# A change to a kernel

A Trainium2 kernel in raw Bass. Each change is traced through the code before it is run; then its result is given, and at the end why.

## The inputs

The reference program's inputs, by name, type and shape:

~~~text
x: float32 [50000, 128]
src: int32 [25000]
dst: int32 [25000]
edge_attr_128: float32 [25000, 128]
edge_type_1001: int32 [25000]
edge_weight: float32 [25000]
L0_gnn_W_self: float32 [2, 128, 128]
L0_gnn_b_self: float32 [2, 128]
L0_gnn_W_neigh: float32 [2, 128, 128]
L0_gnn_b_neigh: float32 [2, 128]
L0_gnn_layer_bias: float32 [2, 128]
L0_gnn_W_agg: float32 [128, 128]
L0_gnn_b_agg: float32 [128]
L1_gnn_W_lin: float32 [128, 128]
L1_gnn_b_lin: float32 [128]
L1_gnn_W_msg: float32 [128, 128]
L1_gnn_b_msg: float32 [128]
L1_gnn_W_upd: float32 [256, 128]
L1_gnn_b_upd: float32 [128]
L2_gnn_W1: float32 [256, 256]
L2_gnn_b1: float32 [256]
L2_gnn_ln_g: float32 [256]
L2_gnn_ln_b: float32 [256]
L2_gnn_W2: float32 [256, 128]
L2_gnn_b2: float32 [128]
L3_gnn_rel_emb: float32 [1001, 128]
L3_gnn_W1: float32 [128, 128]
L3_gnn_W2: float32 [128, 128]
L3_gnn_ln1_g: float32 [128]
L3_gnn_ln1_b: float32 [128]
L3_gnn_ln2_g: float32 [128]
L3_gnn_ln2_b: float32 [128]
~~~

## The kernel

This version passes the check below. Parts that the changes do not touch are left out, as marked.

~~~python
from contextlib import ExitStack
import concourse.bass as bass
from concourse import mybir
F32 = mybir.dt.float32
F16 = mybir.dt.float16
BF16 = mybir.dt.bfloat16
I32 = mybir.dt.int32
U16 = mybir.dt.uint16
ALU = mybir.AluOpType
ACT = mybir.ActivationFunctionType
AX_X = mybir.AxisListType.X
PE_ENGINE = mybir.EngineType.PE
ACT_ENGINE = mybir.EngineType.Activation
POOL_ENGINE = mybir.EngineType.Pool
P = 128
# ... lines 16 to 20 left out
K = 4
# ... lines 22 to 25 left out
TILES = -(-E // P)
FULL_PARTS = E // TILES
REST = E - FULL_PARTS * TILES
BATCHES = TILES // K
# ... lines 30 to 34 left out
RING = 16
# ... lines 36 to 38 left out
NEED = 104 - RING
EVAC = 4
ROW_RING = 8
FIELDS = 8
RECORD = {"dst": FIELDS + D, "src": FIELDS}
# ... lines 44 to 48 left out
def pipeline(engine, n, unroll, stages, tail=1):
# ... lines 50 to 55 left out
    def step(j, u):
        for item in stages:
            if item is SETTLE:
                engine.drain()
# ... lines 60 to 68 left out
    with engine.Fori(first // body, end // body) as j:
# ... lines 70 to 75 left out
def program(nc, t, out):
    ctx = ExitStack()
    with ctx:
        def sb(name, shape, dt=F32):
            return ctx.enter_context(nc.sbuf_tensor(name, shape, dt))
        def sem(name):
            return ctx.enter_context(nc.semaphore(name))
# ... lines 83 to 85 left out
        sum_d = {n: dram(f"sums_{n}", (GROUPS * P, ROWS)) for n in ("l0a", "l0b", "l1", "l2", "l3a", "l3b")}
        rec_d = {n: dram(f"records_by_{n}", (P * TILES, width), I32) for n, width in RECORD.items()}
        inv_d = {n: dram(f"inverse_{n}", (GROUPS * 3, ROWS), BF16) for n in ("l0", "l1", "l3")}
# ... lines 89 to 130 left out
        record = sb("record", [P, TILES, FIELDS], I32)
        place = {"src": sb("place_src", [P, TILES], I32)}
        sorted_by = {"dst": sb("sorted_by_dst", [P, TILES, FIELDS], I32)}
        node_at = {n: sb(f"node_at_{n}", [P, STEPS]) for n in ("dst", "src")}
        link3 = sb("link3", [3 * K + 3, 8, P], BF16)
        step_tab = {n: sb(f"step_tab_{n}", [1, FOURS, 2 * K], I32) for n in ("dst", "src")}
        wait_tab = {n: sb(f"wait_tab_{n}", [1, FOURS, 2], I32) for n in ("dst", "src")}
        group_tab = {n: sb(f"group_tab_{n}", [1, 104], I32) for n in ("dst", "src")}
        ring_tab = {n: sb(f"ring_tab_{n}", [1, 56], I32) for n in ("dst", "src")}
        group_at = {"src": sb("group_at_src", [P, STEPS + 3])}
        pick0 = {"src": sb("pick0_src", [P, STEPS])}
        pick1 = {"src": sb("pick1_src", [TILES - P, STEPS])}
        early = -(-nc.sbuf_base // 64) * 64
        sorted_by["src"] = sb("sorted_by_src", [P, TILES, FIELDS], I32)
# ... lines 145 to 148 left out
        class Arena:
            def __init__(self, at):
                self.at = at
            def __call__(self, name, shape, dt=F32):
# ... lines 153 to 155 left out
                held = nc.alloc_sbuf_tensor_at(name, shape, dt, offset=self.at)
                self.at += -(-size // 64) * 64
                return held
        front = Arena(base)
        total_row = {n: front(f"total_row_{n}", [1, GROUPS]) for n in ("dst", "src")}
        total_col = {n: front(f"total_col_{n}", [GROUPS, 1]) for n in ("dst", "src")}
# ... lines 162 to 169 left out
        place["dst"] = front("place_dst", [P, TILES], I32)
        group_at["dst"] = front("group_at_dst", [P, STEPS + 3])
        pick0["dst"] = front("pick0_dst", [P, STEPS])
        pick1["dst"] = front("pick1_dst", [TILES - P, STEPS])
# ... lines 174 to 202 left out
        low_f = {n: front(f"low_{n}", [P, TILES]) for n in ("dst", "src")}
        member = front("member", [P, TILES, GROUPS], BF16)
        pause = front("pause", [P, 100])
        row = front("row", [P, ROW_RING, K, FIELDS + D], I32)
# ... lines 207 to 216 left out
        parts = {n: front(f"parts_{n}", [GROUPS, 3, ROWS], BF16) for n in ("l0", "l1", "l3")}
        class Window:
            def __init__(self, name, at, hits, evacs, pair):
                held = Arena(at)
                self.hits, self.evacs, self.pair = hits, evacs, pair
                self.hit = held(f"hit{name}", [P, hits, ROWS], BF16)
                self.got = [held(f"got{name}{n}", [P, RING, D]) for n in range(1 + pair)]
                self.rest = [held(f"rest{name}{n}", [P, RING, D]) for n in range(1 + pair)]
                self.tail = [held(f"tail{name}{n}", [P, RING, 2 * D], BF16) for n in range(1 + pair)]
                self.evac = [held(f"evac{name}{n}", [P, evacs, ROWS]) for n in range(1 + pair)]
                self.got_hi = [buf[:, :, :].bitcast(BF16) for buf in self.got]
                self.rest_hi = [buf[:, :, :].bitcast(BF16) for buf in self.rest]
                self.hit_at, self.evac_at, self.end = at, held.at - (1 + pair) * evacs * ROWS * 4, held.at
            def free_below(self, end):
                first, last = (base - self.hit_at) // (2 * ROWS), -(-(end - self.hit_at) // (2 * ROWS))
                return 1 + max(i for i in range(STEPS) if first <= i % self.hits < last)
# ... lines 233 to 279 left out
        s_relst = sem("s_relst")
# ... lines 281 to 294 left out
        s_parts = sem("s_parts")
        s_partst = sem("s_partst")
        s_scat = [sem(f"s_scat{b}") for b in range(4)]
        s_row = [sem(f"s_row{b}") for b in range(ROW_RING)]
        s_scattered = sem("s_scattered")
        s_sorted = sem("s_sorted")
        s_tab1 = sem("s_tab1")
        s_tab2 = sem("s_tab2")
# ... lines 303 to 308 stand in the diff
        pool_step = sem("pool_step")
        sp_step = sem("sp_step")
        class Count:
            def __init__(self, semaphore, base):
                self.sem, self.base = semaphore, base
            def __call__(self, n):
                return self.sem, self.base + n
        WINDOWS = {"l0a": ("dst", SRC, t["x"], "weight"), "l0b": ("dst", SRC, x1_d, "weight"),
                   "l1": ("src", DST, xa_d, "plain"),
                   "l3a": ("dst", SRC, xc_d, "rel"), "l3b": ("dst", SRC, x5_d, "rel")}
        BUFFERS = {name: paired if name == "l0a" else single for name in WINDOWS}
        def edge_totals(name):
            w = BUFFERS[name]
            rel_loads = 16 * (WINDOWS[name][3] == "rel")
            made = {"hit": STEPS, "msg": BATCHES, "zero": GROUPS, "step": STEPS, "out": GROUPS * (1 + w.pair), "free": BATCHES * w.pair,
                    "refl": BATCHES * (rel_loads > 0)}
            for b in range(4):
                made[f"got{b}"] = 64 * len(range(b, BATCHES, 4))
                made[f"rel{b}"] = rel_loads * len(range(b, BATCHES, 4))
                made[f"pair{b}"] = 16 * w.pair * len(range(b, BATCHES, 4))
            for b in range(w.evacs):
                made[f"st{b}"] = 16 * (1 + w.pair) * len(range(b, GROUPS, w.evacs))
# ... lines 331 to 357 left out
                    handles[key], reached[key] = sem(key), 0
                made[name] = Count(handles[key], reached[key])
                reached[key] += total
            return made
        edge_s = {name: counts("e", edge_totals(name)) for name in WINDOWS}
        node_s = {phase: counts("n", node_totals(phase)) for phase in PHASES}
        ENGINES = 5
# ... lines 365 to 371 stand in the diff
            if group is not None:
                engine.wait_ge(*s[f"st{group % w.evacs}"](16 * (1 + w.pair) * (group // w.evacs + 1)))
                return
            for slot in range(w.evacs):
                engine.wait_ge(*s[f"st{slot}"](16 * (1 + w.pair) * len(range(slot, GROUPS, w.evacs))))
        def groups_out(engine, phase, groups):
            engine.wait_ge(*edge_s[FEEDS[phase]]["out"]((1 + BUFFERS[FEEDS[phase]].pair) * groups))
        def stores_done(engine, phase):
            for slot in range(4):
                engine.wait_ge(*node_s[phase][f"st{slot}"](16 * len(range(slot, GROUPS, 4))))
# ... lines 382 to 403 left out
        SORTS = ("dst", "src")
# ... lines 405 to 408 left out
        def attr_parts(b):
            v, full, k = t["edge_attr_128"], FULL_PARTS * TILES, b * K
            held = row[:, b % ROW_RING, :, FIELDS:FIELDS + D].bitcast(F32)
            whole = v[0:full, :].rearrange("(p k) d -> p k d", k=TILES)
            parts = [(held[lo:hi, :, :], whole[lo:hi, k:k + K, :]) for lo, hi in ((0, P - 16), (P - 16, FULL_PARTS))]
            if k + K <= REST:
                parts.append((held[FULL_PARTS:FULL_PARTS + 1, :, :], v[full + k:full + k + K, :].rearrange("(a k) d -> a k d", a=1)))
# ... lines 416 to 424 stand in the diff
            def held(semaphore, value):
                sp.wait_ge(semaphore, value)
                sp.sem_inc(sp_step, 1)
            sp.wait_ge(s_cdve, 1)
            for part, ap in edge_parts("dst", dst_i):
                sp.dma_start(part, ap).then_inc(s_dst, 16)
            sp.wait_ge(s_cdve, 2)
            for tile, ap in small_loads:
                sp.dma_start(tile[tuple(slice(None) for _ in tile.shape)], ap).then_inc(s_win, 16)
            sp.wait_ge(s_bpart, 1)
            for i in range(3):
                sp.dma_start(bias3[i:i + 1, :], bparts[0:1, i, :]).then_inc(s_brow, 16)
            for i in range(3):
                for k in range(K):
                    sp.dma_start(bmsg_k[K * i + k:K * i + k + 1, k * D:(k + 1) * D], bparts[0:1, i, BMSG:BMSG + D]).then_inc(s_brow, 16)
                    sp.dma_start(bmsg_k[3 * K + i:3 * K + i + 1, k * D:(k + 1) * D], bparts[0:1, i, BUPD:BUPD + D]).then_inc(s_brow, 16)
            sp.wait_ge(s_relok, 1)
            sp.dma_start(rel_d.rearrange("(p r) d -> p r d", r=11), rel_in[:, :, :]).then_inc(s_relst, 16)
            def rows_by_group(name):
                return inv_d[name].rearrange("(g a) n -> g a n", a=3)
            for at, name in enumerate(("l0", "l3", "l1")):
                sp.wait_ge(s_parts, at + 1)
                sp.dma_start(rows_by_group(name), parts[name][:, :, :]).then_inc(s_partst, 16)
# ... lines 448 to 456 stand in the diff
                if WINDOWS[name][3] == "rel":
                    for b in range(BATCHES):
                        if b >= 4:
                            sp.wait_ge(*s["refl"](b - 3))
                        sp.dma_start(rel[:, b % 4, :, :], rel_edge_d[:, b * K:(b + 1) * K, :]).then_inc(s[f"rel{b % 4}"].sem, 16)
                if BUFFERS[name].pair:
                    attr = rec_d["dst"].rearrange("(p k) f -> p k f", p=P)
                    for b in range(BATCHES):
                        if b >= 4:
                            sp.wait_ge(*s["free"](b - 3))
                        at = b * K % RING
                        sp.dma_start(paired.got[1][:, at:at + K, :].bitcast(I32), attr[:, b * K:b * K + K, FIELDS:FIELDS + D])\
                          .then_inc(s[f"pair{b % 4}"].sem, 16)
                if name == "l0b":
                    reload(sp, "src")
            def nodes(phase, front, front_free, late, ready, dest, lag):
                s = node_s[phase]
                sp.wait_ge(*edge_s[FEEDS[phase]]["step"](BUFFERS[FEEDS[phase]].free_below(loaded_to)))
                def fetch_rows(buf, table):
                    def fetch(i, slot, semaphore):
                        p = LAST_NODES if table.shape[0] == N and isinstance(i, int) and i == GROUPS - 1 else P
                        sp.dma_start(buf[0:p, slot, :, :], table[bass.ds(i * ROWS, p * K), :].rearrange("(p k) d -> p k d", k=K))\
                          .then_inc(semaphore, 16)
                    return fetch
                def fetch_block(buf, table, count):
                    def fetch(i, slot, semaphore):
                        sp.dma_start(buf[0:count, slot, :], table[bass.ds(i * count, count), :]).then_inc(semaphore, 16)
# ... lines 484 to 486 left out
                def load(i, q, slot):
                    if later(i, 8):
                        for f in front_free:
                            held(*s[f](i - 7))
                    if isinstance(i, int) and i < 8:
                        sums_stored(sp, phase, i)
                    elif isinstance(i, int) and i == 8:
                        sums_stored(sp, phase)
                    for kind, buf, table in front:
                        KINDS[kind](buf, table)(i, slot, s[f"in{slot}"].sem)
                def late_load(kind, buf, table, name, free):
                    def stage(i, q, slot):
                        if later(i, 4):
                            held(*s[free](i - 3))
                        KINDS[kind](buf, table)(i, slot % 4, s[f"{name}{slot % 4}"].sem)
                    return stage
                def store(i, q, slot):
                    held(*s[ready](i + 1))
                    p = LAST_NODES if dest is out and isinstance(i, int) and i == GROUPS - 1 else P
                    sp.dma_start(dest[bass.ds(i * ROWS, p * K), :].rearrange("(p k) d -> p k d", k=K),
                                 xout[0:p, slot % 4, :, :]).then_inc(s[f"st{slot % 4}"].sem, 16)
# ... lines 508 to 526 stand in the diff
        def _(pool):
            def held(semaphore, value):
                pool.wait_ge(semaphore, value)
                pool.sem_inc(pool_step, 1)
            pool.memset(ident[:, :], 0.0)
            pool.memset(neg_half[:, :], -0.5)
            pool.memset(pos_half[:, :], 0.5)
            pool.memset(below_p[:, :], 0.0)
# ... lines 535 to 548 left out
            def scatter(name, rows):
                n = SORTS.index(name)
                for b in range(BATCHES):
                    if b >= 4:
                        held(s_scat[b % 4], base_of(n, b % 4) + 64 * (b // 4))
                    of = rows(b)
                    for k in range(b * K, b * K + K):
                        pool.indirect_dma_start(out=rec_d[name], out_offset=bass.IndirectOffsetOnAxis(ap=place[name][:, k:k + 1], axis=0),
                                                in_=of(k), in_offset=None)\
                            .then_inc(s_scat[b % 4], 16)
                for b in range(4):
                    held(s_scat[b], base_of(n + 1, b))
                pool.sem_inc(s_scattered, 1)
            def as_placed(b):
                if b % 7 == 0:
                    held(s_place, b // 7 + 1)
# ... lines 565 to 567 left out
                held(s_row[b % ROW_RING], rows_in(b))
                return lambda k: row[:, b % ROW_RING, k % K, :]
            def as_turned(b):
                if b == 0:
                    held(s_place, 14)
                held(*node_s["d0"]["tx"](2 * b + 1))
                return lambda k: record[:, k, :]
            def base_of(n, b):
                return n * 64 * len(range(b, BATCHES, 4))
            pool.wait_ge(s_rel_in, 16)
            pool.tensor_tensor(rel_sq[:, :, :], rel_in[:, :, :], rel_in[:, :, :], ALU.mult).then_inc(s_relsq, 1)
# ... lines 579 to 585 stand in the diff
                by, field, table, kind = WINDOWS[name]
                for b in range(BATCHES):
                    if b >= 4:
                        j = b - 4
                        if j % 4 == 0:
                            _, free = nc.values_load_multi_w_load_instructions(
                                ring_tab[by][0:1, j:j + 4], engines=[POOL_ENGINE], min_val=1, max_val=STEPS + 1,
                                skip_runtime_bounds_check_because=IN_RANGE)
# ... lines 594 to 599 stand in the diff
                            .then_inc(s[f"got{b % 4}"].sem, 16)
            def add_x(i, q, slot):
                s = node_s["d1"]
                held(*s["xT"](i + 1))
                held(*s[f"in{slot}"](48 * (q + 1)))
                pool.tensor_tensor(sums[:, slot, :], sums[:, slot, :], xT[:, slot % 4, :], ALU.add).then_inc(s["add"].sem, 1)
            def join(i, q, slot):
                s = node_s["d1"]
                held(*s["act"](i + 1))
                if later(i, 2):
                    held(*s["y"](i - 1))
                pool.tensor_tensor(x2T[:, slot % 2, :], above[:, slot % 2, :], below[:, slot % 2, :], ALU.subtract)\
                    .then_inc(s["x2"].sem, 1)
            def scale(phase, layer):
                s = node_s[phase]
                def stage(i, q, slot):
                    held(*s["unit"](i + 1))
# ... lines 617 to 619 left out
            def power(phase, n, ready, done):
                s = node_s[phase]
                def stage(i, q, slot):
                    held(*s[ready](i + 1))
# ... lines 624 to 626 left out
                    held(*s[f"root{n}"](i + 1))
# ... lines 628 to 630 left out
            def rel_rows(half):
                b = half // 2
                if half % 2 == 0 and b >= 4:
                    held(rel_put[b % 4], 16 * (b // 4))
                for k in range(2 * (half % 2), 2 * (half % 2) + 2):
                    pool.indirect_dma_start(out=rel_get[:, b % 4, k, :], out_offset=None, in_=rel_d,
                                            in_offset=bass.IndirectOffsetOnAxis(ap=sorted_by["dst"][:, b * K + k, TYPE:TYPE + 1], axis=0))\
                        .then_inc(rel_got[b % 4], 16)
            def rel_store(b):
                held(rel_got[b % 4], 64 * (b // 4 + 1))
                pool.dma_start(rel_edge_d[:, b * K:(b + 1) * K, :], rel_get[:, b % 4, :, :]).then_inc(rel_put[b % 4], 16)
            def d2():
# ... lines 643 to 649 left out
                        g = i - behind
                        if 0 <= g < GROUPS:
                            root(g, g // 8, g % 8)
                    if i % 2 and 4 <= i < GROUPS + 4:
                        rel_store(i // 2 - 2)
                for b in range(4):
                    held(rel_put[b], 16 * len(range(b, BATCHES, 4)))
# ... lines 657 to 671 stand in the diff
        def _(dve):
            dve.memset(dst_i[:, :], int(NO_NODE))
            dve.memset(src_i[:, :], int(NO_NODE))
            dve.memset(type_i[:, :], 0)
            dve.memset(weight[:, :], 0.0)
            dve.drain().then_inc(s_cdve, 1)
            dve.memset(bias3[:, :], 0.0)
# ... lines 679 to 688 left out
            def members(name, nodes):
# ... lines 690 to 695 left out
                for c in range(4):
                    k = slice(c * BATCHES, (c + 1) * BATCHES)
                    dve.tensor_tensor(member[:, k, :],
                                      iota_t[:, 0:GROUPS].rearrange("p (a b) -> p a b", a=1).to_broadcast([P, BATCHES, GROUPS]),
                                      bin_f[:, k].rearrange("p (k a) -> p k a", a=1).to_broadcast([P, BATCHES, GROUPS]), ALU.is_equal)\
# ... lines 701 to 717 left out
            def places(name):
# ... lines 719 to 726 left out
                dve.sem_inc(s_summed, 1)
# ... lines 728 to 730 left out
                for i in range(BATCHES):
                    j = i % CHUNKS
                    if i >= 2:
                        dve.wait_ge(s_moved, BATCHES * n + i - ((1, 3)[j] if j < 2 else 2) + 1)
# ... lines 735 to 766 left out
            def in_parts(name, plus, least):
# ... lines 768 to 777 left out
                dve.tensor_tensor(parts[name][:, 2, :], remain[:, :], parts[name][:, 1, :], ALU.subtract).then_inc(s_parts, 1)
                dve.drain()
            def step_tables(name):
# ... lines 781 to 793 left out
                dve.tensor_scalar(past_ring[:, 0:BATCHES], iota_t[0:GROUPS, K - 1:K - 1 + TILES:K], end_col[:, 0:1], None, ALU.is_ge)
# ... lines 795 to 799 left out
                dve.tensor_tensor(ring_tab[name][:, 0:BATCHES], ps[0:1, 7, STEPS + 3:STEPS + 3 + BATCHES], iota_t[0:1, K:K + TILES:K], ALU.add)
# ... lines 801 to 810 left out
                dve.tensor_scalar(wait_tab[name][:, :, 1], tab_i[:, 1, K - 1:STEPS + 3:K], 1, GROUPS, ALU.add, ALU.min)
                dve.drain()
                dve.tensor_scalar(wait_tab[name][:, :, 0], tab_i[:, 3, K - 1:STEPS + 3:K], 1, BATCHES, ALU.add, ALU.min)
                dve.tensor_copy(step_tab[name][:, :, 0:K], tab_i[:, 2, :].rearrange("a (q j) -> a q j", j=K))
                dve.tensor_scalar(tab_i[:, 0, :], tab_i[:, 1, :], BANKS - 1, None, ALU.bitwise_and)
                dve.drain()
                dve.tensor_copy(step_tab[name][:, :, K:2 * K], tab_i[:, 0, :].rearrange("a (q j) -> a q j", j=K))
# ... lines 818 to 824 stand in the diff
                dve.tensor_copy(keys_t1[:, :], ps[0:TILES - P, 6, P:2 * P])
                dve.drain().then_inc(s_tab3, 1)
            def nodes_of_steps(name):
                n = SORTS.index(name)
                dve.wait_ge(s_tab5, n + 1)
                dve.scalar_tensor_tensor(out=node_at[name][:, :], in0=group_at[name][:, 0:STEPS], scalar=-float(ROWS), in1=ps[:, 7, 0:STEPS],
                                         op0=ALU.mult, op1=ALU.add)
                dve.drain()
            dve.wait_ge(s_dst, 32)
            members("dst", dst_i)
# ... lines 835 to 837 left out
            places("dst")
# ... lines 839 to 846 left out
            step_tables("dst")
# ... lines 848 to 875 left out
               .then_inc(s_relok, 1)
            lows("dst")
            in_parts("l0", 1.0, 1.0)
            in_parts("l3", 0.0, 1.0)
            members("src", src_i)
            places("src")
            step_tables("src")
# ... lines 883 to 891 stand in the diff
                by, field, table, kind = WINDOWS[name]
                w = BUFFERS[name]
                hit, got, HITS = w.hit, w.got[0], w.hits
                made = [0]
                def hits(upto):
                    for i in range(made[0], min(upto, STEPS)):
                        if i >= HITS:
                            dve.wait_ge(*s["step"](i - HITS + 1))
                        dve.tensor_scalar(hit[:, i % HITS, :], node_of[:, :], node_at[by][:, i:i + 1], None, ALU.is_equal)\
                           .then_inc(s["hit"].sem, 1)
                    made[0] = max(made[0], min(upto, STEPS))
                def four(buf, b):
# ... lines 904 to 911 stand in the diff
                                          sorted_by[by][:, b * K:b * K + K, WEIGHT:WEIGHT + 1].bitcast(F32).to_broadcast([P, K, D]), ALU.mult)
                        dve.drain()
                    if kind == "rel":
                        dve.wait_ge(*s[f"rel{b % 4}"](16 * (b // 4 + 1)))
                        for k in range(K):
                            dve.tensor_tensor_reduce(out=prod[:, k, :], in0=got[:, (b * K + k) % RING, :], in1=rel[:, b % 4, k, :], scale=-2.0,
                                                     scalar=0.0, op0=ALU.mult, op1=ALU.add, accum_out=dot4[:, b % 2, k:k + 1])
# ... lines 919 to 923 left out
                        last.then_inc(s["refl"].sem, 1)
                        dve.drain()
                    if w.pair:
                        dve.wait_ge(*s[f"pair{b % 4}"](16 * (b // 4 + 1)))
                    for n in range(1 + w.pair):
                        dve.tensor_tensor(four(w.rest[n], b), four(w.got[n], b), upper(w.got_hi[n], b), ALU.subtract)
                    dve.drain()
# ... lines 931 to 937 stand in the diff
            def row_stats(*items, behind=1):
                def rows(n, buf, given):
                    def stage(i, q, slot):
                        for there in given:
                            dve.wait_ge(*there(i + 1))
                        for k in range(K):
                            dve.bn_stats(stat[:, n, k, :], buf[:, slot % buf.shape[1], k, :])
# ... lines 945 to 991 left out
            def d1():
# ... lines 993 to 1000 left out
                nodes_of_steps("src")
# ... lines 1002 to 1038 left out
                    if not layer:
                        dve.tensor_tensor(a, a, b3[:, layer:layer + 1, :].to_broadcast([P, K, D]), ALU.add).then_inc(s["norm"].sem, 1)
                        return
                    dve.wait_ge(*s["shifted"](i + 1))
                    dve.tensor_tensor(a, a, rows_of(6 + slot % 2), ALU.add).then_inc(s["res2"].sem, 1)
                pipeline(dve, GROUPS, 8, [(average(s, 4, None, 2), 3), (add_beta, 9)] +
                         row_stats((5, 0, products_d3, s["var"], s["mm"]), *([(9, 2, aff, s["o2"])] if layer else []), behind=0))
# ... lines 1046 to 1060 stand in the diff
            act.wait_ge(s_cdve, 1)
            for name, tile in (("src", src_i), ("edge_type_1001", type_i), ("edge_weight", weight)):
                for part, ap in edge_parts(name, tile):
                    act.dma_start(part, ap).then_inc(s_eload, 16)
            act.dma_start(rel_in[:, :, :], t["L3_gnn_rel_emb"].rearrange("(p r) d -> p r d", r=11)).then_inc(s_rel_in, 16)
            for b in range(BATCHES):
                if b >= ROW_RING:
                    act.wait_ge(s_scat[b % 4], 64 * (b // 4 - 1))
                if b == 0:
                    act.wait_ge(s_record, 1)
                for part, ap in attr_parts(b):
                    act.dma_start(part, ap).then_inc(s_row[b % ROW_RING], 16)
# ... lines 1073 to 1080 stand in the diff
                by = WINDOWS[name][0]
                w = BUFFERS[name]
                halves = ((0, sum_d[name]), (1, sum_d["l2"]))[0:1 + w.pair]
                def clear(g):
                    for h, _ in halves:
# ... lines 1086 to 1091 stand in the diff
                    if g % 4 == 0:
                        _, done = nc.values_load_multi_w_load_instructions(
                            group_tab[by][0:1, g:g + 4], engines=[ACT_ENGINE], min_val=1, max_val=STEPS,
                            skip_runtime_bounds_check_because=IN_RANGE)
                    if g >= w.evacs:
                        act.wait_ge(*s[f"st{slot}"](16 * len(halves) * (g // w.evacs)))
                    act.wait_ge(s["step"].sem, done[g % 4] & 511)
                    for h, _ in halves:
                        act.activation(w.evac[h][:, slot, :], ps[:, BANKS * h + g % BANKS, :], ACT.Copy).then_inc(s["out"].sem, 1)
                    act.wait_ge(*s["out"](len(halves) * (g + 1)))
                    if g + BANKS < GROUPS:
                        clear(g)
                    for h, dest in halves:
                        act.dma_start(dest[g * P:(g + 1) * P, :], w.evac[h][:, slot, :]).then_inc(s[f"st{slot}"].sem, 16)
# ... lines 1106 to 1165 left out
                def relu(i, q, slot):
                    act.wait_ge(*s["norm"](i + 1))
                    if later(i, 4):
                        act.wait_ge(*s[f"st{slot % 4}"](16 * (2 * q + slot // 4)))
                    act.activation(xout[:, slot % 4, :, :], aff[:, slot, :, :], ACT.Relu).then_inc(s["act"].sem, 1)
                pipeline(act, GROUPS, 8, [(norm("d3b", xout, "norm", None, aff, 2, "rstd2"), 11) if layer else (relu, 10),
                                          (norm(phase, aff, "unit", "norm" if layer else "act", products_d3), 7)])
# ... lines 1173 to 1187 stand in the diff
            def four_members(name, chunk):
                return member[:, bass.ds(chunk * K, K), :].rearrange("p k b -> p (k b)")
            def over_four(ap):
                return ap.rearrange("p (a b) -> p a b", a=1).to_broadcast([ap.shape[0], K, GROUPS])
            def moved(name):
                n = SORTS.index(name)
                for i in range(BATCHES):
                    pe.wait_ge(s_member, 4 * n + K * i // BATCHES + 1)
                    if (K * i + K - 1) // BATCHES > K * i // BATCHES:
                        pe.wait_ge(s_member, 4 * n + (K * i + K - 1) // BATCHES + 1)
                    h = i % CHUNKS % 2
                    last = pe.matmul(ps[:, 2 + h, 0:K * GROUPS], ident_bf[:, :], four_members(name, i), start=(i < 2),
                                     stop=(i >= BATCHES - 2), skip_group_check=True)
# ... lines 1201 to 1216 left out
                for i in range(BATCHES):
                    pe.wait_ge(s_spot, BATCHES * n + i + 1)
# ... lines 1219 to 1226 left out
            def counted(name):
                n = SORTS.index(name)
                if n:
                    pe.wait_ge(s_parts, 2)
# ... lines 1231 to 1240 left out
                pe.sem_inc(s_counted, 1)
            def keys_of_tiles(name):
                n = SORTS.index(name)
                pe.wait_ge(s_tab3, 2 * n + 1)
                pe.transpose(ps[:, 6, 0:P], keys_s[:, 0:P], ident[:, :])
                pe.transpose(ps[0:TILES - P, 6, P:2 * P], keys_s[:, P:TILES], ident[:, :]).then_inc(s_tab4, 1)
            def nodes_of_steps(name):
                n = SORTS.index(name)
                pe.wait_ge(s_tab3, 2 * n + 2)
                pe.matmul(ps[:, 7, 0:STEPS], keys_t0[:, :], pick0[name][:, :], start=True, stop=False)
                pe.matmul(ps[:, 7, 0:STEPS], keys_t1[:, :], pick1[name][:, :], start=False, stop=True).then_inc(s_tab5, 1)
            pe.wait_ge(s_cdve, 3)
            moved("dst")
            step_tables("dst")
            pe.wait_ge(s_win, 16 * len(small_loads))
            pe.matmul(ps[:, 0, 0:D], w_linT[:, :], w_upd[:, 0, :], start=True, stop=True, skip_group_check=True)
            pe.matmul(ps[:, 0, D:2 * D], w_msgT[:, :], w_upd[:, 1, :], start=True, stop=True, skip_group_check=True)
            pe.matmul(ps[0:1, 0, 2 * D:3 * D], b_lin[:, :], w_upd[:, 0, :], start=True, stop=True, skip_group_check=True)
            pe.matmul(ps[0:1, 0, 3 * D:4 * D], b_msg[:, :], w_upd[:, 1, :], start=True, stop=True, skip_group_check=True).then_inc(s_comb, 1)
            counted("dst")
            moved("src")
            step_tables("src")
            counted("src")
# ... lines 1264 to 1270 stand in the diff
                by = WINDOWS[name][0]
                def numbers(table, q, lo, hi):
                    return nc.values_load_multi_w_load_instructions(
                        table[by][0:1, q, lo:hi], engines=[PE_ENGINE], min_val=0, max_val=TILES,
                        skip_runtime_bounds_check_because=IN_RANGE)[1]
                def waits_of(q):
                    return nc.values_load_multi_w_load_instructions(
                        wait_tab[by][0:1, q:q + 2, :].rearrange("a q f -> a (q f)"), engines=[PE_ENGINE], min_val=0, max_val=TILES,
                        skip_runtime_bounds_check_because=IN_RANGE)[1]
                w = BUFFERS[name]
                def products(i, slot, bank):
                    slot = nc.s_assert_within(slot, 0, RING - 1, skip_runtime_bounds_check_because=IN_RANGE)
                    bank = nc.s_assert_within(bank, 0, BANKS - 1, skip_runtime_bounds_check_because=IN_RANGE)
                    for h in range(1 + w.pair):
                        into = ps[:, BANKS * h:BANKS * h + BANKS, :][:, bass.ds(bank, 1), :].rearrange("p a n -> p (a n)")
                        for part in (w.got_hi[h][:, bass.ds(slot, 1), 1:2 * D:2], w.rest_hi[h][:, bass.ds(slot, 1), 1:2 * D:2],
                                     w.tail[h][:, bass.ds(slot, 1), 0:D]):
                            last = pe.matmul(into, part.rearrange("p a d -> p (a d)"), w.hit[:, i % w.hits, :], start=False, stop=False,
                                             skip_group_check=True)
                    last.then_inc(s["step"].sem, 1)
                waits = waits_of(0)
                of = numbers(step_tab, 0, 0, 2 * K)
                for q in range(FOURS):
                    ready, clear = waits[2 * (q % 2):2 * (q % 2) + 2]
                    pe.wait_ge(*s["hit"](min(K * q + K, STEPS)))
                    pe.wait_ge(s["msg"].sem, ready & 63)
                    pe.wait_ge(s["zero"].sem, clear & 127)
                    for j in range(min(K, STEPS - K * q)):
                        products(K * q + j, of[j], of[K + j])
                    if q + 1 < FOURS:
                        of = numbers(step_tab, q + 1, 0, 2 * K)
                        if q % 2:
                            waits = waits_of(q + 1)
                if name == "l0b":
                    keys_of_tiles("src")
# ... lines 1306 to 1327 left out
            def bias(bank, lo, n, width):
                pe.matmul(ps[:, bank, 0:ROWS], ones_bf[:, :],
                          bias3[:, lo:lo + width].rearrange("p (a d) -> p a d", a=1).to_broadcast([P, n, width]),
# ... lines 1331 to 1347 left out
            def d1():
# ... lines 1349 to 1369 left out
                nodes_of_steps("src")
# ... lines 1371 to 1457 left out
                    if later(i, 2):
                        pe.wait_ge(*s["res2"](i - 1))
                    b = 6 + slot % 2
                    bias(b, BLN, K, D)
                    pe.matmul(ps[:, b, :], ident[:, :], xres[:, slot % 4, :, :].rearrange("p k d -> p (k d)"), start=False, stop=True,
                              skip_group_check=True).then_inc(s["shifted"].sem, 1)
                pipeline(pe, GROUPS, 8, ([(shifted, 8)] if layer else []) + [(products, 4), (spread(s, 4, 2), 2)])
# ... lines 1465 to 1479 stand in the diff
    import numpy as _np
    import concourse.bacc as _bacc
    from concourse import mybir as _mybir
    from concourse.bass_utils import run_bass_kernel_spmd as _run
    nc = _bacc.Bacc("TRN2", target_bir_lowering=False, num_devices=1)
    arrays, tensors = {}, {}
    for name, value in inputs.items():
# ... lines 1487 to 1496 left out
~~~

## The check

Each version is built for the chip and then run in the instruction-level simulator with its race detector on. The run must end, and the outputs must be finite and agree with the reference within bounds. A version can fail by a data race, a semaphore race, a deadlock, NaN or inf, wrong values, a read of memory that it has not written, or a refusal by the build. The simulator fills memory that was never written with NaN and refuses most reads of bytes that still belong to an earlier tile.

## Change 1, to the kernel above

~~~diff
--- before.py
+++ after.py
@@ -303,6 +303,7 @@
         s_tab3 = sem("s_tab3")
         s_tab4 = sem("s_tab4")
         s_tab5 = sem("s_tab5")
+        s_nodes = sem("s_nodes")
         s_stage = sem("s_stage")
         rel_got = [sem(f"rel_got{b}") for b in range(4)]
         rel_put = [sem(f"rel_put{b}") for b in range(4)]
@@ -365,7 +366,8 @@
         def stage_end(engine):
             engine.drain().then_inc(s_stage, 1)
         def stage_begin(engine, n):
-            engine.wait_ge(s_stage, ENGINES * n)
+            if n:
+                engine.wait_ge(s_stage, ENGINES * n)
         FEEDS = {"d0": "l0a", "d1": "l0b", "d2": "l1", "d3a": "l3a", "d3b": "l3b"}
         def sums_stored(engine, phase, group=None):
             w, s = BUFFERS[FEEDS[phase]], edge_s[FEEDS[phase]]
@@ -416,9 +418,16 @@
             return parts
         def rows_in(b):
             return 16 * sum(3 + (i * K + K <= REST) for i in range(b % ROW_RING, b + 1, ROW_RING))
+        RELOADS = {"dst": ((0, 16), (16, TILES)), "src": ((0, TILES),)}
+        def setup_done(engine):
+            engine.wait_ge(s_parts, 4)
+            engine.wait_ge(s_partst, 96)
+            engine.wait_ge(s_relst, 16)
         def reload(engine, name):
             engine.wait_ge(s_scattered, SORTS.index(name) + 1)
-            engine.dma_start(sorted_by[name][:, :, :], rec_d[name].rearrange("(p k) f -> p k f", p=P)[:, :, 0:FIELDS]).then_inc(s_sorted, 16)
+            whole = rec_d[name].rearrange("(p k) f -> p k f", p=P)
+            for lo, hi in RELOADS[name]:
+                engine.dma_start(sorted_by[name][:, lo:hi, :], whole[:, lo:hi, 0:FIELDS]).then_inc(s_sorted, 16)
         block = ctx.enter_context(nc.Block())
         @block.sync
         def _(sp):
@@ -448,9 +457,8 @@
             sp.wait_ge(s_parts, 4)
             for i in range(3):
                 sp.dma_start(linked_d.rearrange("(g a k) p -> g a (k p)", a=3, k=K)[:, i, :], linked[:, :]).then_inc(s_partst, 16)
-            sp.wait_ge(s_partst, 96)
-            sp.wait_ge(s_relst, 16)
-            stage_end(sp)
+            setup_done(sp)
+            sp.wait_ge(s_scattered, 1)
             def edges(name, n):
                 stage_begin(sp, n)
                 s = edge_s[name]
@@ -508,19 +516,19 @@
                 pipeline(sp, GROUPS, 8, [(load, 0)] + [(late_load(*item[:-1]), item[-1]) for item in late] + [(store, lag)])
                 stores_done(sp, phase)
                 stage_end(sp)
-            edges("l0a", 1)
+            edges("l0a", 0)
             nodes("d0", [("rows", xin, t["x"]), ("sums", sums, sum_d["l0a"]), ("inv", inv3, inv_d["l0"])], ["tx", "nT"], [],
                   "act", x1_d, 9)
-            edges("l0b", 2)
+            edges("l0b", 1)
             nodes("d1", [("rows", xin, x1_d), ("sums", sums, sum_d["l0b"]), ("inv", inv3, inv_d["l0"])], ["tx", "nT"],
                   [("rows", xres, t["x"], "ra", "res", 7)], "norm", xa_d, 14)
-            edges("l1", 3)
+            edges("l1", 2)
             nodes("d2", [("rows", xin, xa_d), ("sums", sums, sum_d["l1"]), ("inv", inv3, inv_d["l1"]), ("link", link3, linked_d)],
                   ["res", "nT", "mm"], [("sums", sums2, sum_d["l2"], "ra", "hm", 2)], "norm", xc_d, 13)
-            edges("l3a", 4)
+            edges("l3a", 3)
             nodes("d3a", [("sums", sums, sum_d["l3a"]), ("inv", inv3, inv_d["l3"])], ["nT"], [("rows", xin, xc_d, "ra", "mm", 1)],
                   "act", x5_d, 12)
-            edges("l3b", 5)
+            edges("l3b", 4)
             nodes("d3b", [("sums", sums, sum_d["l3b"]), ("inv", inv3, inv_d["l3"])], ["nT"],
                   [("rows", xin, x5_d, "ra", "mm", 1), ("rows", xres, xc_d, "rb", "shifted", 5)], "norm", out, 13)
         @block.gpsimd
@@ -579,7 +587,8 @@
             pool.wait_ge(s_relss, 1)
             pool.tensor_tensor(rel_nm[:, :], rel_ss[:, :], pos_half[0:91, :], ALU.pow).then_inc(s_relnm, 1)
             scatter("dst", as_placed)
-            stage_end(pool)
+            setup_done(pool)
+            held(s_sorted, 16)
             def edges(name, n):
                 stage_begin(pool, n)
                 s = edge_s[name]
@@ -594,6 +603,8 @@
                         held(s["step"].sem, free[j % 4] & 511)
                         if BUFFERS[name].pair:
                             pool.sem_inc(s["free"].sem, 1)
+                    if name == "l0a" and b == RELOADS["dst"][0][1] // K:
+                        held(s_sorted, 32)
                     for k in range(b * K, b * K + K):
                         pool.indirect_dma_start(out=BUFFERS[name].got[0][:, k % RING, :], out_offset=None, in_=table,
                                                 in_offset=bass.IndirectOffsetOnAxis(ap=sorted_by[by][:, k, field:field + 1], axis=0))\
@@ -657,15 +668,15 @@
             def beside(work):
                 work()
                 stage_end(pool)
-            edges("l0a", 1)
+            edges("l0a", 0)
             beside(lambda: scatter("src", as_turned))
-            edges("l0b", 2)
+            edges("l0b", 1)
             beside(lambda: pipeline(pool, GROUPS, 8, [(add_x, 4), (join, 8), (power("d1", 0, "var", "rstd"), 12)]))
-            edges("l1", 3)
+            edges("l1", 2)
             beside(d2)
-            edges("l3a", 4)
+            edges("l3a", 3)
             beside(lambda: pipeline(pool, GROUPS, 8, [(scale("d3a", 0), 8), (power("d3a", 0, "var", "rstd"), 6)]))
-            edges("l3b", 5)
+            edges("l3b", 4)
             beside(lambda: pipeline(pool, GROUPS, 8, [(scale("d3b", 1), 8), (power("d3b", 0, "var", "rstd"), 6),
                                                       (power("d3b", 2, "o2", "rstd2"), 10)]))
         @block.vector
@@ -818,7 +829,7 @@
                 dve.drain()
             def keys_of_tiles(name):
                 n = SORTS.index(name)
-                dve.wait_ge(s_sorted, 16 * (n + 1))
+                dve.wait_ge(s_sorted, (32, 48)[n])
                 dve.tensor_copy(keys_s[:, :], sorted_by[name][:, :, (DKEY, SKEY)[n]].bitcast(F32)).then_inc(s_tab3, 1)
                 dve.wait_ge(s_tab4, n + 1)
                 dve.tensor_copy(keys_t0[:, :], ps[:, 6, 0:P])
@@ -883,9 +894,6 @@
             lows("src")
             in_parts("l1", 0.0, 1.0)
             dve.tensor_scalar(linked[:, :], ps[0:GROUPS, 1, :], 1.0, None, ALU.min).then_inc(s_parts, 1)
-            keys_of_tiles("dst")
-            nodes_of_steps("dst")
-            stage_end(dve)
             def edges(name, n):
                 stage_begin(dve, n)
                 s = edge_s[name]
@@ -904,8 +912,7 @@
                     return buf[:, (b * K) % RING:(b * K) % RING + K, :]
                 def upper(buf, b):
                     return buf[:, (b * K) % RING:(b * K) % RING + K, 1:2 * D:2]
-                hits(32)
-                for b in range(BATCHES):
+                def message(b):
                     dve.wait_ge(*s[f"got{b % 4}"](64 * (b // 4 + 1)))
                     if kind == "weight":
                         dve.tensor_tensor(four(got, b), four(got, b),
@@ -931,7 +938,21 @@
                     for n in range(1 + w.pair):
                         last = dve.tensor_tensor(four(w.tail[n], b)[:, :, 0:D], four(w.rest[n], b), upper(w.rest_hi[n], b), ALU.subtract)
                     last.then_inc(s["msg"].sem, 1)
-                    hits(min(32 + 18 * (b + 1), b * K + K + NEED))
+                def ahead_of(b):
+                    if w.pair:
+                        return min(8 + 32 * b, b * K + K + NEED)
+                    return min(32 + 18 * (b + 1), b * K + K + NEED)
+                if w.pair:
+                    message(0)
+                    keys_of_tiles("dst")
+                    nodes_of_steps("dst")
+                    dve.sem_inc(s_nodes, 1)
+                    hits(ahead_of(0))
+                else:
+                    hits(32)
+                for b in range(w.pair, BATCHES):
+                    message(b)
+                    hits(ahead_of(b))
                 hits(STEPS)
                 if name == "l0b":
                     keys_of_tiles("src")
@@ -1046,15 +1067,15 @@
             def nodes(phase):
                 phase()
                 stage_end(dve)
-            edges("l0a", 1)
+            edges("l0a", 0)
             nodes(d0)
-            edges("l0b", 2)
+            edges("l0b", 1)
             nodes(d1)
-            edges("l1", 3)
+            edges("l1", 2)
             nodes(d2)
-            edges("l3a", 4)
+            edges("l3a", 3)
             nodes(lambda: d3("d3a", 0))
-            edges("l3b", 5)
+            edges("l3b", 4)
             nodes(lambda: d3("d3b", 1))
         @block.scalar
         def _(act):
@@ -1073,8 +1094,7 @@
                 act.dma_start(row[:, b % ROW_RING, :, 0:FIELDS], record[:, b * K:b * K + K, :]).then_inc(s_row[b % ROW_RING], 16)
             act.wait_ge(s_cdve, 3)
             reload(act, "dst")
-            act.wait_ge(s_sorted, 16)
-            stage_end(act)
+            setup_done(act)
             def edges(name, n):
                 stage_begin(act, n)
                 s = edge_s[name]
@@ -1086,6 +1106,8 @@
                         last = act.activation(ps[:, BANKS * h + g % BANKS, :], zeros[:, :], ACT.Copy)
                     last.then_inc(s["zero"].sem, 1)
                 for b in range(BANKS):
+                    if w.pair and b == 2:
+                        act.wait_ge(s_nodes, 1)
                     clear(b)
                 for g in range(GROUPS):
                     slot = g % w.evacs
@@ -1173,15 +1195,15 @@
             def nodes(phase):
                 phase()
                 stage_end(act)
-            edges("l0a", 1)
+            edges("l0a", 0)
             nodes(d0)
-            edges("l0b", 2)
+            edges("l0b", 1)
             nodes(d1)
-            edges("l1", 3)
+            edges("l1", 2)
             nodes(d2)
-            edges("l3a", 4)
+            edges("l3a", 3)
             nodes(lambda: d3("d3a", 0))
-            edges("l3b", 5)
+            edges("l3b", 4)
             nodes(lambda: d3("d3b", 1))
         @block.tensor
         def _(pe):
@@ -1264,7 +1286,6 @@
             keys_of_tiles("dst")
             nodes_of_steps("dst")
             pe.wait_ge(s_brow, 16 * (3 + 6 * K))
-            stage_end(pe)
             def edges(name, n):
                 stage_begin(pe, n)
                 s = edge_s[name]
@@ -1465,15 +1486,15 @@
             def nodes(phase):
                 phase()
                 stage_end(pe)
-            edges("l0a", 1)
+            edges("l0a", 0)
             nodes(d0)
-            edges("l0b", 2)
+            edges("l0b", 1)
             nodes(d1)
-            edges("l1", 3)
+            edges("l1", 2)
             nodes(d2)
-            edges("l3a", 4)
+            edges("l3a", 3)
             nodes(lambda: d3("d3a", 0))
-            edges("l3b", 5)
+            edges("l3b", 4)
             nodes(lambda: d3("d3b", 1))
 _TURNED = ("L0_gnn_W_self", "L0_gnn_W_neigh", "L0_gnn_W_agg", "L1_gnn_W_lin", "L1_gnn_W_msg", "L3_gnn_W1", "L3_gnn_W2")
 def kernel(**inputs):
~~~

### Trace

1. The diff, in order.
- A new semaphore `s_nodes` is added.
- `stage_begin` skips its wait for n = 0.
- `RELOADS` and `setup_done` are new, and `reload("dst")` becomes two DMAs into `sorted_by["dst"]` tiles 0:16 and 16:TILES, both on `s_sorted`.
- SP loses its first `stage_end` and gains `setup_done` and a wait on `s_scattered`.
- All engines' stage numbers drop by one.
- Pool loses its first `stage_end`; it now waits `s_sorted` at 16, and at 32 before b = 4 of l0a.
- DVE waits at (32, 48) in `keys_of_tiles`, and its dst call and `nodes_of_steps` move into l0a after `message(0)`. `hits` for the pair window follow `ahead_of`.
- ACT drops its wait `s_sorted` 16 and its `stage_end`, and clears banks with b >= 2 only after `s_nodes`.
- PE loses its first `stage_end`.

2. Stage counts. `stage_end` adds 1 per engine to `s_stage`. Before, l0b waited 5*2 = 10, from set-up and d0. Now set-up adds nothing, d0 adds 5, and l0b waits 5*1 = 5. The last window, l3b, waits 20 after d0, d1, d2 and d3a. No engine can add its second increment before its own next `stage_begin` passes. The totals agree.

3. Could the moved key work deadlock? PE reaches `keys_of_tiles("dst")` and waits `s_tab3` 1. DVE first runs `message(0)`, which needs got0 at 64 from Pool and pair0 at 16 from SP. Pool needs `setup_done` and `s_sorted`; SP needs `setup_done` and `s_scattered` 1. `s_parts` 4 is added by DVE before `edges`, `s_partst` 96 and `s_relst` by SP's own DMAs. ACT reloads after scatter without needing `s_nodes`. Nothing in that chain waits on PE's key work, so it proceeds: DVE copies keys, PE transposes, DVE answers, PE multiplies, DVE adds `s_nodes`. No cycle.

4. Are hits supplied soon enough? For the pair, `ahead_of(0)` = min(8, 0+4+88) = 8, `ahead_of(1)` = min(40, 96) = 40, `ahead_of(2)` = min(72, 100) = 72, `ahead_of(3)` = min(104, 104) = 104. The old bound at b = 3 was min(104, 104) = 104. Thus before `message(4)`, which is the first that needs a ring slot freed, the same number of hits exists. From b = 4 the second term b*4+92 rules in both forms. `hits(STEPS)` ends it. The ring supply is unchanged where it can block.

5. PSUM during the moved work. The transposes write bank 6, the matmuls bank 7. For the pair ACT clears `BANKS * h + b`; the record of eight banks in two halves makes BANKS 4. b = 0 and 1 touch banks 0, 4, 1, 5; b = 2 touches 2 and 6, b = 3 touches 3 and 7. The wait stands at b == 2, before either key bank is written. `dve.sem_inc(s_nodes, 1)` follows `dve.drain()` in `nodes_of_steps`, so DVE's read of bank 7 has ended. DVE's `linked` read of bank 1 carries the fourth `s_parts`, which `setup_done` awaits. The clear is ordered.

6. Does the window overwrite `pick0["dst"]` or `group_at["dst"]`, which live in `front`, before their late reads? The hit buffer is the first in each `Window`, and `free_below` shows it may lie over `base`. l0a's first `hits` call comes after `nodes_of_steps`, which waited `s_tab5`. The addresses of got, rest and tail against those names are in left-out lines, so only the hit part can be closed.

7. Which waits went with the removed barrier? PE's `s_brow` wait of 16*(3+6K) used to precede everyone's l0a. `setup_done` waits `s_parts`, `s_partst` and `s_relst`, not `s_brow`. The brow DMAs read `bparts`, whose place is left out; whether a window covers it is undecided.

8. Table reads. Pool's `ring_tab` and ACT's `group_tab` come from `step_tables`, which ends in drains before `s_parts` 4. PE's `step_tab` reads follow its `s_tab3` waits, which DVE signals later still. These are ordered.

9. The split reload. `reload(act, "dst")` issues
`engine.dma_start(sorted_by[name][:, lo:hi, :], ...).then_inc(s_sorted, 16)`
for (0, 16) and then (16, TILES), with no wait between. Both are in flight on one semaphore, final value 32. Pool then does `held(s_sorted, 16)` and gathers with `sorted_by[by][:, k, field]` for k = 0..15. Question: does 16 mean the first half has landed?

10. The Trainium skill's DMA page states that a DMA's increments come from up to 16 engines finishing independently, that completion is not FIFO per issuing engine, and that two DMAs in flight on one semaphore can let a wait pass before the first has landed. With 128 partitions outermost, k = 16. For instance 15 increments of the first DMA and 1 of the second give 16 while one engine's share of tiles 0:16 is still missing. Issuing both from ACT does not settle this. So the value 16 can be met by different increments.

11. Does another wait close it? `setup_done(pool)` covers `s_parts`, `s_partst` and `s_relst` only. `s_scattered` covers the source rows, not the loads. ACT formerly waited `s_sorted` 16 with only one DMA outstanding, and that was exact. The later `held(s_sorted, 32)` stands at b = 4, after batches 0 to 3 have gathered with those indices. DVE's weight read in `message(0)` is ordered through got0 and inherits the same doubt. The kernel's other printed loads with partial waits use one semaphore per slot, as `s_row[b % ROW_RING]` and `got{b % 4}` do. Nothing closes it.

12. The other new `s_sorted` waits: DVE's 32 is the full total of both DMAs, and 48 follows a single src DMA issued in l0b after l0a's waits. Both are exact. Pool's 16 alone is ambiguous.

13. Weighing. The intermediate wait on a shared DMA semaphore is present on every schedule as an ambiguous wait, and it is met at Pool's entry to l0a. Stale index reads would be its consequence, and the `bparts` overlap is only possible. A semaphore race is forecast as the first failure; the remaining doubt is whether the detector treats two loads of one queue as ordered.

Verdict before the run: it fails with a semaphore race (chance of passing: 24 in 100).

### Result

The version failed with a semaphore race.

~~~text
SemaphoreRace: Pool (I-6683) waits for semaphore $144 s_sorted >= 16, which can be met by Activation (I-27954) (incremented it to 16) and also by Activation (I-27955) (incremented it to 32): on hardware the wait may pass after either.
~~~

## Trying a fix

Steps 9 to 12 found it: Pool waits `s_sorted` for 16, and Activation's I-27954 and I-27955 are the two loads of `reload("dst")`. The second must be ordered after the first's increments; a wait in the issuing loop does so and leaves 32 and 48 valid.

~~~diff
--- before.py
+++ after.py
@@ -428,4 +428,6 @@
             whole = rec_d[name].rearrange("(p k) f -> p k f", p=P)
             for lo, hi in RELOADS[name]:
+                if lo:
+                    engine.wait_ge(s_sorted, 16)
                 engine.dma_start(sorted_by[name][:, lo:hi, :], whole[:, lo:hi, 0:FIELDS]).then_inc(s_sorted, 16)
         block = ctx.enter_context(nc.Block())
~~~

ACT now issues tiles 16:TILES only after tiles 0:16 have raised `s_sorted` to 16, so 16 has one meaning and the totals stay 32 and 48. The wait needs only ACT's own load, so no cycle arises. The single `src` load has `lo` 0 and is untouched. What remains is a fault hidden so far: `bparts`, `pick0["dst"]` or `group_at["dst"]` may lie under a buffer of the first window, in left-out lines. Chance of passing: 77 in 100.

The patched version passed the check.

The run confirms that ordering the second load's increments after the first's removes the semaphore race; the patched version was not run on a chip. The patch cures the fault but adds more order than needed: the two loads, which are independent, no longer overlap, and ACT stands in the loop until the first has landed. A semaphore for the first piece alone, awaited by Pool and DVE, with 16 taken off the `s_sorted` counts of the later waits, would keep that overlap. The "must" above is therefore too strong: on the shared semaphore the second load could also be ordered after Pool's wait, and with separate semaphores it needs no order after the first.

## Why change 1 failed

The deciding rule comes from the message and from the Trainium skill's DMA page: a DMA's completion count is made up engine by engine, so a wait below the joint total of two DMAs in flight tells neither piece's arrival. Before the change one "dst" reload DMA, with ACT's wait for its whole count ahead of the stage barrier, protected these lines.

A run on a chip could go wrong too: the skill page records stale partitions on trn2 from this pattern in one test program, and here Pool could gather with indices not yet loaded (not run).

The trace in hindsight. The forecast was right. Steps 9 to 11 decided it, and they hold. The counts in step 4 recompute: 8, 40, 72 and 104, with the old bound also 104 at b = 3.

Step 5's "makes BANKS 4" rests on a left-out definition. Step 8's `group_tab` write is in left-out lines. Steps 6 and 7 left window overlaps open; the patched version has the same `setup_done` without `s_brow` and passed, so the check does not object there, which settles nothing about the chip. Step 13's doubt about two loads of one queue is settled: the detector does not treat their completions as ordered by the queue, and it accepted them once the issuing engine waited between them.

To carry over. When a consumer waits for only part of what several DMAs add to one semaphore, check that the increments of every DMA that the wait does not count are ordered after the wait or after the increments that it counts; the issuing queue does not order the DMAs' completions.
